# A change to a kernel

A Trainium2 kernel in raw Bass. Each change is traced through the code before it is run; then its result is given, and at the end why.

## The inputs

From the reference program:

~~~python
kernel_name = 'mk_gps_d2_gnn_r16_65ac3d'
~~~

The reference program's inputs, by name, type and shape:

~~~text
x: float32 [1250, 768]
src: int32 [21250]
dst: int32 [21250]
L0_gnn_W1: float32 [768, 768]
L0_gnn_a_src1: float32 [4, 192]
L0_gnn_a_dst1: float32 [4, 192]
L0_gnn_b1: float32 [768]
L0_gnn_W2: float32 [768, 768]
L0_gnn_a_src2: float32 [4, 192]
L0_gnn_a_dst2: float32 [4, 192]
L0_gnn_b2: float32 [768]
L0_mix_qkv_w: float32 [2304, 768]
L0_mix_qkv_b: float32 [2304]
L0_mix_proj_w: float32 [768, 768]
L0_mix_proj_b: float32 [768]
L0_mix_rf: float32 [256, 96]
L0_ffn_router_w: float32 [4, 768]
L0_ffn_router_b: float32 [4]
L0_ffn_w1: float32 [4, 768, 1536]
L0_ffn_b1: float32 [4, 1536]
L0_ffn_w2: float32 [4, 1536, 768]
L0_ffn_b2: float32 [4, 768]
L0_ffn_ln_g: float32 [768]
L0_ffn_ln_b: float32 [768]
L1_gnn_W1: float32 [768, 768]
L1_gnn_att_src1: float32 [768]
L1_gnn_att_dst1: float32 [768]
L1_gnn_b1: float32 [768]
L1_gnn_W2: float32 [768, 768]
L1_gnn_att_src2: float32 [768]
L1_gnn_att_dst2: float32 [768]
L1_gnn_b2: float32 [768]
L1_mix_Wq: float32 [768, 768]
L1_mix_bq: float32 [768]
L1_mix_Wk: float32 [768, 768]
L1_mix_bk: float32 [768]
L1_mix_Wv: float32 [768, 768]
L1_mix_bv: float32 [768]
L1_mix_Wo: float32 [768, 768]
L1_mix_bo: float32 [768]
L1_ffn_router_w: float32 [8, 768]
L1_ffn_w1: float32 [8, 128, 768]
L1_ffn_w2: float32 [8, 768, 128]
~~~

## The kernel

This version passes the check below. Parts that the changes do not touch are left out, as marked.

~~~python
import concourse.bass as bass
from concourse import mybir
from contextlib import ExitStack
F32 = mybir.dt.float32
BF16 = mybir.dt.bfloat16
U16 = mybir.dt.uint16
I32 = mybir.dt.int32
U32 = mybir.dt.uint32
ALU = mybir.AluOpType
ACT = mybir.ActivationFunctionType
AX = mybir.AxisListType.X
N, D = 1250, 768
T, NT = 125, 10
# ... lines 14 to 20 left out
TG = [(0, 4), (4, 4), (8, 2)]
PAIRS = [(2 * i, 2) for i in range(5)]
LN_GROUPS = [PAIRS, PAIRS, TG]
LN_AT = [0, 5, 10]
HALF = D // 2
# ... lines 26 to 31 left out
MH, MD, RF = 8, 96, 256
# ... lines 33 to 62 left out
def plan():
    V, A = [], []
    def turned(stage, groups=range(3)):
        A.extend(("tr", stage, g, k) for g in groups for k in range(KD))
    def gat(layer):
        heads = H0 if layer < 2 else 1
        def rows(h):
            A.extend(("p", layer, h, i, q) for i in range(2) for q in range(3))
        for what, i in front(layer):
# ... lines 72 to 75 left out
            elif what == "asrow":
                A.extend(("asrow", layer, i, q) for q in range(3))
            elif what == "rows":
                rows(i)
        if heads > 1:
            A.append(("pt", layer))
            V.extend(("acc", layer, h, b) for h in range(heads) for b in range(5))
        elif layer == 2:
# ... lines 84 to 90 stand in the diff
        for _ in range(n):
            V.append(keys.pop(0))
    for half in range(2):
        for t in range(NT):
            V.append(("v", t, half))
            some_keys(KEYS_BESIDE[half * NT + t])
    def qk(b):
        for i, x in enumerate("kq"):
# ... lines 99 to 103 left out
    for h in range(MH):
        A.extend(("pk", h, i) for i in range(5))
        A.extend(("pq", h, m, c) for m in range(2) for c in range(3))
# ... lines 107 to 109 left out
        V.extend(("num", h, i) for i in range(2))
# ... lines 111 to 162 left out
def gps_kernel(nc, w, out):
    V_LIST, A_LIST = plan()
    V_AT = {name: i for i, name in enumerate(V_LIST)}
    A_AT = {name: i for i, name in enumerate(A_LIST)}
# ... lines 167 to 175 left out
    with ctx:
        def sem(name):
            return ctx.enter_context(nc.semaphore(name))
        ARENA = 53200
        arena = ctx.enter_context(nc.sbuf_tensor("arena", [128, ARENA], F32))
# ... lines 181 to 183 left out
        def mem(at, *shape):
            n = 1
            for s in shape:
                n *= s
            assert at + n <= ARENA, (at, shape)
            v = arena[:, at:at + n]
            if len(shape) == 1:
                return v
            names = "abcd"[:len(shape)]
            return v.rearrange(f"p ({' '.join(names)}) -> p {' '.join(names)}",
                               **{k: s for k, s in zip(names[1:], shape[1:])})
        XT_AT, B_AT, C_AT, D_AT = 0, 7500, 15260, 22940
        W_AT = D_AT + 6250
        F_AT = W_AT + KD * (D + 8)
        ROW_AT = ARENA - 6 * D
        K_AT = ROW_AT - 952
        XT = mem(XT_AT, KD, N)
        Y = mem(C_AT, NT, D)
        NEG = arena[:, C_AT:C_AT + 6250].bitcast(BF16).rearrange("p (a b) -> p a b", a=NT)
        CT = arena[:, D_AT:D_AT + 6250].bitcast(U16).rearrange("p (a b) -> p a b", a=NT)
# ... lines 204 to 226 left out
        RS = small(12)
# ... lines 228 to 282 left out
        WP = mem(F_AT, KD, D)
        CS = [mem(F_AT + 4608, N), mem(F_AT + 4608 + N, N), mem(C_AT + 6250, N)]
        COUNTS = [arena[:, at:at + N].bitcast(U16).rearrange("p (a b) -> p a b", a=2)
                  for at in (F_AT + 7108, ROW_AT + N, ROW_AT + 2 * N)]
        SLOT_M = [mem(F_AT + 8358 + i * D, D) for i in range(2)]
# ... lines 288 to 290 left out
        HN_LOW, HN_HIGH = mem(F_AT + 9900, NT, 2, C0 + 1), mem(B_AT, NT, 2, C0 + 1)
        assert F_AT + 13760 <= K_AT
        HN1 = mem(B_AT, NT, D + 1)
        ET4 = [mem(F_AT + i * N, N) for i in range(4)]
        ET1 = [mem(F_AT + i * 2500, NT, 250) for i in range(2)]
        E2_AT = F_AT + 5000
        E24 = [mem(E2_AT + i * N, N) for i in range(2)]
        E21 = mem(E2_AT, NT, 250)
        SUMS = [arena[:, ROW_AT + (2 + i) * D:ROW_AT + (3 + i) * D].bitcast(BF16)[:, 0:N] for i in range(2)]
        PROW_0 = [[mem(F_AT + 7500, N), mem(B_AT + 6360, N)], [mem(B_AT + 3860 + i * N, N) for i in range(2)]]
        SCT = mem(F_AT, N)
        PROW_1 = [[mem(F_AT + 7500 + (2 * s + i) * N, N) for i in range(2)] for s in range(2)]
        PROWS = [PROW_0, PROW_1, PROW_1, PROW_1]
        ASROW_0 = [mem(C_AT + 6250, N), mem(ROW_AT, N)]
# ... lines 305 to 310 stand in the diff
                   for at, n in ((13132, C0), (13132, C0), (9216, D), (10000, D))]
        assert F_AT + 13750 <= K_AT
        def hn(layer, t, h):
            if layer == 0:
                return (HN_LOW if h < 2 else HN_HIGH)[0:T, t, h % 2, :]
            return HN4[0:T, t, h, :]
# ... lines 317 to 333 left out
        WF = [mem(F_AT + i * KD * D, KD, D) for i in range(2)]
        TE = [mem(F_AT + 9216 + i * 500, 500) for i in range(2)]
        TR = [mem(F_AT + 10216 + i * 500, 500) for i in range(2)]
        KVB = mem(F_AT + 11216, KD, 130)
# ... lines 338 to 360 left out
        GT = mem(G_AT + 7488, 3, 4, HALF)
# ... lines 362 to 366 left out
        v_filled, a_filled = sem("v_filled"), sem("a_filled")
        v_drained, a_drained = sem("v_drained"), sem("a_drained")
# ... lines 369 to 386 left out
        neg_loaded, ct_loaded = [sem(f"neg_loaded{i}") for i in range(5)], sem("ct_loaded")
        norm_row_made = sem("norm_row_made")
        wa_made, wa_kept = sem("score_weights_made"), sem("score_weights_kept")
        gw_loaded = [sem(f"gat_weight_loaded{i}") for i in range(4)]
        grow_loaded = [sem(f"gat_rows_loaded{i}") for i in range(4)]
        as_made, p_made, h_ones = sem("source_scores_made"), sem("target_scores_made"), sem("h_ones_made")
        gatb_loaded, bc_loaded = sem("gat1_bias_loaded"), sem("gat0_bias_loaded")
# ... lines 394 to 399 stand in the diff
        y_loaded = [sem(f"tiles_loaded{i}") for i in range(5)]
        y_stored = [sem(f"tiles_stored{i}") for i in range(5)]
        pooled, routed, gate_exp = sem("pooled"), sem("experts_chosen"), sem("gate_exp")
        idx_made = sem("expert_index_made")
        rw_loaded = sem("router_loaded")
# ... lines 405 to 422 left out
        dve_step, act_step, pool_step = sem("dve_step"), sem("act_step"), sem("pool_step")
# ... lines 424 to 426 left out
        def _(pe):
            count = {"V": 0, "A": 0}
            def fill(ring, name):
                at, banks, drained = (V_AT, BANKS_V, v_drained) if ring == "V" else (A_AT, BANKS_A, a_drained)
                i = at[name]
                assert i == count[ring], (name, i, count[ring])
                count[ring] += 1
                if i >= len(banks):
                    pe.wait_ge(drained, i - len(banks) + 1)
                return banks[i % len(banks)]
            def ring_of(stage, k):
                return "V" if stage == "lnf" and k % 2 else "A"
            def mm(o, lhsT, rhs, start, stop, share=False):
                return pe.matmul(o, lhsT, rhs, start=start, stop=stop, skip_group_check=share)
            def turn(stage, source, ready, groups=range(3), table=TG):
                for g in groups:
                    t0, n = table[g]
# ... lines 444 to 451 left out
            def turned(stage, g=2):
                pe.wait_ge(a_drained, A_AT[("tr", stage, g, KD - 1)] + 1)
# ... lines 454 to 475 left out
            for half in range(2):
                for t in range(NT):
                    if half == 0:
                        turn_group_of(t, "ln0", Y, lambda t: pe.wait_ge(x_normed, t + 1), PAIRS)
                    if t == 0:
                        pe.wait_ge(wv_loaded[half], 16)
                    natural_product("V", ("v", t, half), W, HALF, XT, n0=half * HALF, tile=t)
# ... lines 483 to 498 left out
            for h in range(MH):
# ... lines 500 to 514 left out
                pe.wait_ge(a_drained, A_AT[("pk", h, 4)] + 1)
# ... lines 516 to 525 left out
                pe.wait_ge(a_drained, A_AT[("pq", h, 1, 2)] + 1)
# ... lines 527 to 559 left out
            pe.wait_ge(a_drained, A_AT[("h", 0, NT - 1, 0)] + 1)
# ... lines 561 to 567 left out
                    natural_product("V", ("proj", t, half), WP, HALF, AT, n0=half * HALF, tile=t)
            def gat_front(layer):
# ... lines 570 to 575 left out
                for what, i in front(layer):
# ... lines 577 to 591 left out
                    elif what == "turned_s":
                        pe.wait_ge(a_drained, A_AT[("s", 2)] + 1)
# ... lines 594 to 608 left out
            def gat4(layer):
                gat_front(layer)
                turned_columns(layer)
                pe.wait_ge(a_drained, A_AT[("h", layer, NT - 1, 1)] + 1)
                for h in range(H0):
                    banks = [None] * 5
                    for j in range(NT):
                        n = (layer * H0 + h) * NT + j
                        pe.wait_ge(et_made, n + 1)
                        for t in range(NT):
# ... lines 619 to 621 left out
                            last = mm(o, ET4[n % 4][0:T, t * T:(t + 1) * T], hn(layer, j, h),
                                      j == 0 and t % 2 == 0, j == NT - 1, share=True)
# ... lines 624 to 631 left out
            def gat1_turned():
                gat_front(2)
                pe.wait_ge(a_drained, A_AT[("h", 2, NT - 1, 1)] + 1)
                for g in range(5):
                    pe.wait_ge(et_made, 80 + g + 1)
                    for i in range(3):
                        b = fill("V", ("acc", 2, g, i))
                        for k in range(2):
                            ch = slice((2 * i + k) * 128, (2 * i + k + 1) * 128)
                            for j in range(NT):
                                last = mm(b[:, k * 250:(k + 1) * 250], HN1[0:T, j, ch], ET1[g % 2][0:T, j, :],
                                          j == 0, j == NT - 1)
                        last.then_inc(v_filled, 1)
                        if i == 0:
                            pe.wait_ge(et_summed, g + 1)
                            b = fill("V", ("sum", g))
                            mm(b[:, 0:250], ONES[0:T, 0:1].to_broadcast([T, 128]), WSUM[g % 2][0:T],
                               True, True).then_inc(v_filled, 1)
# ... lines 650 to 665 stand in the diff
            turned("gat0")
            gat4(1)
            turn("lnf", XN, lambda t: pe.wait_ge(tile_normed, t + 1))
            pe.wait_ge(pooled, 1)
            b = fill("V", ("logits",))
            mm(b[:, 0:4], ONES[:, 0:1].to_broadcast([128, 128]), POOLC[:, 0:4], True, True).then_inc(v_filled, 1)
            for u in range(11):
                if u < 10:
                    e, c = divmod(u, 5)
                    for i in range(6):
                        if c == 0:
                            pe.wait_ge(f1_first[i] if e == 0 else f1_loaded[e], 16)
                        b = fill("A", ("f1", u, i))
                        for j in range(2):
# ... lines 680 to 682 left out
                            for k in range(KD):
                                last = mm(b[:, j * 250:(j + 1) * 250], W1[:, k, m * 128:(m + 1) * 128],
                                          XT[:, k, c * 250:(c + 1) * 250], k == 0, k == KD - 1)
                        last.then_inc(a_filled, 1)
                if u > 0:
# ... lines 688 to 690 left out
                    for i in range(4):
                        tt, half = divmod(i, 2)
                        b = fill("V", ("f2", u - 1, i))
# ... lines 694 to 713 left out
            def mixer_pair(name, p, weight, weight_sums, i, n):
                low, high = slice(0, 3), slice(3, 6)
                tile = [slice((2 * p + j) * T, (2 * p + j + 1) * T) for j in range(2)]
                xs = XS[i % 2]
                left = [XT[:, low, tile[0]], XT[:, high, tile[0]], xs[:, 3], XT[:, high, tile[1]], xs[:, 0], xs[:, 1], xs[:, 2]]
                right = [weight[:, low, 0:HALF], weight[:, high, 0:HALF], weight[:, high, HALF:], weight_sums[:, 2],
                         weight_sums[:, 0], weight_sums[:, 1], weight[:, low, HALF:]]
                bank_b, bank_c, bank_a = (fill("V", (name, p, j)) for j in "bca")
                def product(j, b, done, begin=False):
                    for k in range(3):
                        last = mm(b[0:T, 0:HALF], left[j - 1][:, k, :], right[j - 1][:, k, :], begin and k == 0, k == 2,
                                  share=True)
                    last.then_inc(done, 1)
# ... lines 727 to 744 left out
                    natural_product("V", ("v1", t, half), WF[0], HALF, XT, n0=half * HALF, tile=t)
# ... lines 746 to 771 left out
                    natural_product("V", ("proj1", t, half), WF[1], HALF, AT, n0=half * HALF, tile=t)
# ... lines 773 to 784 left out
            def down1(c):
                low, high = slice(0, 4), slice(4, 8)
                tile = [slice(0, T), slice(T, 2 * T)]
                ga, gs = GA[c % 2], GS[c % 2]
                left = [ga[:, low, tile[0]], ga[:, high, tile[0]], gs[:, 3], ga[:, high, tile[1]], gs[:, 0], gs[:, 1], gs[:, 2]]
                right = [GW2[:, low, 0:HALF], GW2[:, high, 0:HALF], GW2[:, high, HALF:], GT[:, 2], GT[:, 0], GT[:, 1],
                         GW2[:, low, HALF:]]
                bank_b, bank_c, bank_a = (fill("V", ("g2", c, i)) for i in "bca")
                n = 4 * (c - 1)
                def product(i, b, done, begin=False):
                    for e in range(4):
                        last = mm(b[0:T, 0:HALF], left[i - 1][:, e, :], right[i - 1][:, e, :], begin and e == 0, e == 3,
                                  share=True)
                    last.then_inc(done, 1)
# ... lines 799 to 835 left out
            for c in range(6):
# ... lines 837 to 851 left out
                if c > 0:
# ... lines 853 to 860 left out
                    for i in range(4):
                        tt, half = divmod(i, 2)
# ... lines 863 to 869 left out
        def _(act):
            count = [0]
            own = [0]
            def bank(name):
                i = A_AT[name]
                assert i == count[0], (name, i, count[0])
                count[0] += 1
                return BANKS_A[i % ABANKS]
            def turn(stage, into, bias=None, groups=range(3), table=TG):
                for g in groups:
                    t0, n = table[g]
                    for k in range(KD):
                        act.wait_ge(a_filled, A_AT[("tr", stage, g, k)] + 1)
                        b = bank(("tr", stage, g, k))
                        o, i = into[:, k, t0 * T:(t0 + n) * T], b[:, 0:n * T]
                        if bias is None:
                            act.activation(o, i, ACT.Copy).then_inc(a_drained, 1)
                        else:
                            act.activation(o, i, ACT.Relu, bias=bias[:, k:k + 1]).then_inc(a_drained, 1)
            def deviation(stage, g):
                t0, n = LN_GROUPS[stage][g]
                act.wait_ge(stats_made, LN_AT[stage] + g + 1)
                act.activation(STD[0:T, t0:t0 + n], VAR[0:T, t0:t0 + n], ACT.Sqrt).then_inc(std_made, 1)
            def normalise(stage, g):
                t0, n = LN_GROUPS[stage][g]
                act.wait_ge(scale_made, LN_AT[stage] - LN_AT[1] + g + 1)
                if stage == 1 and g == 0:
                    act.wait_ge(v_filled, V_AT[("acc", 1, H0 - 1, 4)] + 1)
# ... lines 898 to 911 left out
            def squares(blk):
                r = blk % 3
                low = slice(MD, 128)
# ... lines 915 to 925 left out
            for h in range(MH):
                for i in range(5):
                    act.wait_ge(a_filled, A_AT[("pk", h, i)] + 1)
                    b = bank(("pk", h, i))
                    act.activation(PK[0:T, 2 * i:2 * i + 2, :].rearrange("p a b -> p (a b)"), b[0:T, 0:2 * RF],
                                   ACT.Exp).then_inc(a_drained, 1)
                for m in range(2):
                    for c, (n0, n) in enumerate(CH):
                        act.wait_ge(a_filled, A_AT[("pq", h, m, c)] + 1)
                        b = bank(("pq", h, m, c))
                        act.activation(PQ[:, m, n0:n0 + n], b[:, 0:n], ACT.Exp).then_inc(a_drained, 1)
# ... lines 937 to 939 left out
            def rows(layer, h, parts=range(2)):
                for i in parts:
                    for q, (t0, n) in enumerate(TG):
                        act.wait_ge(a_filled, A_AT[("p", layer, h, i, q)] + 1)
                        b = bank(("p", layer, h, i, q))
                        act.activation(PROWS[layer][h % 2][i][:, t0 * T:(t0 + n) * T], b[:, 0:n * T],
                                       ACT.Copy).then_inc(a_drained, 1)
            def step4(layer, i):
# ... lines 948 to 951 left out
                if h == 0:
                    act.wait_ge(a_drained, A_AT[("p", layer, 0, 1, 2)] + 1)
# ... lines 954 to 956 left out
                if m >= 0:
# ... lines 958 to 960 left out
                    else:
                        act.wait_ge(v_filled, V_AT[("acc", ml, mh, 4)] + 1)
                act.activation(ET4[n % 4][0:T, :], PROWS[layer][h % 2][0][0:T, :], ACT.Exp, bias=ASC[0:T, h, j:j + 1])
                if n >= 2:
                    act.wait_ge(larger_made, n - 1)
                act.activation(E24[n % 2][0:T, :], PROWS[layer][h % 2][1][0:T, :], ACT.Exp,
                               bias=AS2[0:T, h, j:j + 1]).then_inc(slopes_made, 1)
            def next_input(g):
                for k in range(KD):
                    act.wait_ge(v_drained, V_AT[("acc", 2, g, k // 2)] + 1)
                    act.activation(XT[:, k, g * 250:(g + 1) * 250], TURNED[k // 2][:, k % 2, :], ACT.Relu,
                                   bias=BC[1][:, k:k + 1]).then_inc(xt_made, 1)
            def step1(layer, i):
# ... lines 974 to 980 stand in the diff
                if layer == 2 and i >= 2:
                    next_input(i - 2)
                act.wait_ge(larger_made, n)
                for j in range(NT):
                    last = act.activation(E21[0:T, j, :], PROW_1[0][1][0:T, cols], ACT.Exp, bias=AS2[0:T, 0, j:j + 1])
                last.then_inc(slopes_made, 1)
            def h_tile(layer, t, half):
                act.wait_ge(a_filled, A_AT[("h", layer, t, half)] + 1)
# ... lines 989 to 996 left out
                else:
                    o = HN1[0:T, t, half * HALF:(half + 1) * HALF]
# ... lines 999 to 1002 left out
                act.activation(o, v, ACT.Copy).then_inc(a_drained, 1)
            def asrow(layer, h):
                for q, (t0, n) in enumerate(TG):
                    act.wait_ge(a_filled, A_AT[("asrow", layer, h, q)] + 1)
                    b = bank(("asrow", layer, h, q))
                    act.activation(ASROWS[layer][h % 2][:, t0 * T:(t0 + n) * T], b[:, 0:n * T],
                                   ACT.Copy).then_inc(a_drained, 1)
# ... lines 1010 to 1012 left out
            act.wait_ge(a_filled, A_AT[("ast",)] + 1)
            act.activation(AST[0:H0 * NT], bank(("ast",))[0:H0 * NT, 0:T], ACT.Copy).then_inc(a_drained, 1)
            def gat(layer):
# ... lines 1016 to 1020 left out
                done = 0
                for what, i in front(layer):
                    if what == "h":
                        h_tile(layer, *i)
                    elif what == "s":
                        n0, n = CH[i]
                        act.wait_ge(a_filled, A_AT[("s", i)] + 1)
                        act.activation(SCT[0:2 * H0, n0:n0 + n], bank(("s", i))[0:2 * H0, 0:n], ACT.Copy).then_inc(a_drained, 1)
                    elif what == "turned_s":
                        act.wait_ge(a_filled, A_AT[("turned_s", 0)] + 1)
                        act.activation(SC2[0:T], bank(("turned_s", 0))[0:T, 0:2 * H0 * NT].rearrange(
                            "p (t a h) -> p a h t", t=NT, a=2), ACT.Copy).then_inc(a_drained, 1)
# ... lines 1033 to 1036 left out
                    else:
                        step(layer, i)
                        done = i + 1
                if layer < 2:
                    act.wait_ge(a_filled, A_AT[("pt", layer)] + 1)
                    b = bank(("pt", layer))
                    act.activation(PT[0:(H0 - 1) * NT].rearrange("p a b -> p (a b)"), b[0:(H0 - 1) * NT, 0:2 * T],
                                   ACT.Copy).then_inc(a_drained, 1)
# ... lines 1045 to 1056 left out
            def turn_lnf(g):
                t0, n = TG[g]
                for k in range(0, KD, 2):
                    act.wait_ge(a_filled, A_AT[("tr", "lnf", g, k)] + 1)
                    b = bank(("tr", "lnf", g, k))
                    act.activation(XT[:, k, t0 * T:(t0 + n) * T], b[:, 0:n * T], ACT.Copy,
                                   accum_out=POOL3[:, k, g:g + 1]).then_inc(a_drained, 1)
# ... lines 1064 to 1076 left out
            for u in range(10):
# ... lines 1078 to 1083 left out
                for i in range(6):
                    act.wait_ge(a_filled, A_AT[("f1", u, i)] + 1)
# ... lines 1086 to 1090 left out
                    last.then_inc(a_drained, 1)
# ... lines 1092 to 1166 left out
        def _(dve):
            count = [0]
            own = [0]
            def bank(name):
                i = V_AT[name]
                assert i == count[0], (name, i, count[0])
                count[0] += 1
                return BANKS_V[i % VBANKS]
            def step(ins):
                ins.then_inc(dve_step, 1)
                own[0] += 1
                return own[0]
            def after(n):
                if n > 0:
                    dve.wait_ge(dve_step, n)
            def now(ins):
                after(step(ins))
# ... lines 1184 to 1192 left out
            def scale(stage, g):
                t0, n = LN_GROUPS[stage][g]
# ... lines 1195 to 1202 left out
            def normalise_x(g):
                t0, n = PAIRS[g]
# ... lines 1205 to 1272 left out
            def qk(blk):
                g, r = divmod(blk, 3)
                part = slice(32 * r, 32 * r + 32)
                low = slice(MD, 128)
                def fold(i, c):
                    n0, n = CH[c]
                    cols = slice(n0, n0 + n)
                    t, t3 = ((QT, QT3), (KT, KT3))[i]
# ... lines 1281 to 1388 left out
            def maximum(layer, h, t):
# ... lines 1390 to 1393 left out
                elif t == 0:
                    dve.wait_ge(a_drained, A_AT[("asrow", layer, h, 2)] + 1)
# ... lines 1396 to 1410 left out
                dve.scalar_tensor_tensor(P2C[0:T, h], ADC[0:T, h], SLOPE, EM[0:T, h], ALU.mult,
                                         ALU.subtract).then_inc(p_made, 1)
            def source_scores(layer):
                hs = slice(0, H0 if layer < 2 else 1)
                dve.wait_ge(a_drained, A_AT[("turned_s", 0) if layer == 1 else ("h", layer, NT - 1, 0)] + 1)
# ... lines 1416 to 1430 left out
            def gat4(layer):
# ... lines 1432 to 1434 left out
                def drain_head(h):
                    for k in range(5):
                        dve.wait_ge(v_filled, V_AT[("acc", layer, h, k)] + 1)
# ... lines 1438 to 1446 left out
                        if h == 0:
                            dve.wait_ge(y_loaded[k], 32)
# ... lines 1449 to 1459 left out
                        dve.wait_ge(v_drained, count[0])
# ... lines 1461 to 1470 left out
                for i in range(H0 * NT):
                    n = layer * H0 * NT + i
                    h, j = divmod(i, NT)
                    et = ET4[n % 4][0:T]
                    dve.wait_ge(slopes_made, n + 1)
                    dve.tensor_tensor(et, et, E24[n % 2][0:T], ALU.max).then_inc(larger_made, 1)
                    dve.wait_ge(larger_made, n + 1)
                    dve.scalar_tensor_tensor(et, et, 1.0, CT[0:T, j, :], ALU.min, ALU.mult).then_inc(et_made, 1)
                    if h > 0 and j == 1:
                        drain_head(h - 1)
                    if layer == 1 and h > 0 and 3 <= j < 8:
                        dve.wait_ge(v_drained, V_AT[("acc", layer, h - 1, 4)] + 1)
                        after(own[0])
                        for t in (2 * j - 6, 2 * j - 5):
                            step(dve.bn_stats(STATS4[0:T, t, h - 1, :], Y[0:T, t, (h - 1) * C0:h * C0]))
                    if (layer, i) == (0, 25):
                        dve.wait_ge(gw_loaded[1], 208)
                        dve.tensor_copy(WS8[:, :, 0:2 * H0], WA1S).then_inc(wa_made, 1)
                drain_head(H0 - 1)
            def gat1(layer):
                gat_front(layer)
# ... lines 1492 to 1511 stand in the diff
                        if t in (5, 7):
                            scale(2, t // 6)
                    if g == 4:
                        scale(2, 2)
                def drain_turned(g):
                    dve.wait_ge(v_filled, V_AT[("sum", g)] + 1)
                    b0 = bank(("acc", 2, g, 0))
                    if g > 0:
                        dve.wait_ge(v_drained, V_AT[("acc", 2, g - 1, 2)] + 1)
                    now(dve.reciprocal(WRCP, bank(("sum", g))[:, 0:250]))
                    if g > 0:
                        dve.wait_ge(xt_made, KD * g)
                    for i in range(3):
                        dve.wait_ge(v_filled, V_AT[("acc", 2, g, i)] + 1)
                        b = b0 if i == 0 else bank(("acc", 2, g, i))
                        dve.tensor_tensor(TURNED[i], b[:, 0:500].rearrange("p (a b) -> p a b", a=2),
                                          WRCP.unsqueeze(1).to_broadcast([128, 2, 250]), ALU.mult).then_inc(v_drained, 1)
# ... lines 1529 to 1537 stand in the diff
                        dve.wait_ge(larger_made, n)
                        et = ET1[(g - 1) % 2][0:T]
                        dve.scalar_tensor_tensor(et, et, 1.0, CT[0:T, :, (g - 1) * 250:g * 250], ALU.min,
                                                 ALU.mult).then_inc(et_made, 1)
                        if layer == 2:
                            dve.wait_ge(et_made, n)
                            dve.tensor_reduce(WSUM[(g - 1) % 2][0:T], et.rearrange("p a b -> p b a"), AX,
                                              ALU.add).then_inc(et_summed, 1)
                    if g > 1:
                        drain(g - 2)
                    if g < 5:
                        larger(n, g)
                    if layer == 2 and g == 2:
                        score_weights(3, range(KD))
                drain(4)
            gat4(0)
            gat4(1)
            for g, (t0, n) in enumerate(TG):
                for k in range(1, KD, 2):
                    dve.wait_ge(v_filled, V_AT[("tr", "lnf", g, k)] + 1)
                    b = bank(("tr", "lnf", g, k))
                    dve.tensor_scalar(XT[:, k, t0 * T:(t0 + n) * T], b[:, 0:n * T], 1.0, 0.0, ALU.mult, ALU.add,
                                      accum_out=POOL3[:, k, g:g + 1]).then_inc(v_drained, 1)
            dve.wait_ge(rw_loaded, 32)
            dve.wait_ge(v_drained, count[0])
            dve.wait_ge(a_drained, A_AT[("tr", "lnf", 2, KD - 2)] + 1)
# ... lines 1564 to 1569 left out
            dve.wait_ge(v_drained, count[0])
# ... lines 1571 to 1587 left out
            dve.tensor_tensor(LV[:, 1:2], LV[:, 1:2], LV[:, 0:1], ALU.subtract).then_inc(routed, 1)
# ... lines 1589 to 1602 left out
            def clamp(u, i):
                dve.wait_ge(a_drained, A_AT[("f1", u, i)] + 1)
# ... lines 1605 to 1623 left out
            def pair_output(c):
                dve.wait_ge(v_drained, count[0])
# ... lines 1626 to 1665 left out
            for u in range(11):
# ... lines 1667 to 1682 left out
                if u > 0:
# ... lines 1684 to 1686 left out
                    for i in range(4):
                        tt, half = divmod(i, 2)
# ... lines 1689 to 1701 left out
            def weight_sums(w, o):
                w11, w12, w21, w22 = (w[:, 3 * i:3 * i + 3, j * HALF:(j + 1) * HALF] for i in range(2) for j in range(2))
# ... lines 1704 to 1709 left out
            def x_sum(i, part):
                p, o = (i if i < 5 else i - 4), XS[i % 2]
                a11, a12, a21, a22 = (XT[:, 3 * k:3 * k + 3, (2 * p + j) * T:(2 * p + j + 1) * T] for j in range(2) for k in range(2))
# ... lines 1713 to 1727 left out
            def mixer_pair(name, p, n, o, bias, sums_of, elus):
                bank_b, bank_c, bank_a = (bank((name, p, j)) for j in "bca")
                shape = (lambda v: v) if name == "k1" else (lambda v: v.rearrange("p (a b) -> p a b", a=3))
                def first(b, tt, h, done):
# ... lines 1732 to 1841 left out
            wide = lambda x: x[0:T].unsqueeze(2).to_broadcast([T, NT, E1])
# ... lines 1843 to 1870 left out
            def gated_sums(c):
                a, s = GA[c % 2], GS[c % 2]
                a11, a12, a21, a22 = (a[:, 4 * j:4 * j + 4, i * T:(i + 1) * T] for i in range(2) for j in range(2))
# ... lines 1874 to 1877 left out
            def drain_parts(c):
# ... lines 1879 to 1881 left out
                bank_b, bank_c, bank_a = (bank(("g2", c, i)) for i in "bca")
# ... lines 1883 to 1908 left out
            for c in range(6):
# ... lines 1910 to 1935 left out
                if c == 1:
                    dve.wait_ge(gw2_loaded, 16)
                    w11, w12, w21, w22 = (GW2[:, 4 * i:4 * i + 4, j * HALF:(j + 1) * HALF] for i in range(2) for j in range(2))
# ... lines 1939 to 1941 left out
                    for i in range(4):
                        tt, half = divmod(i, 2)
# ... lines 1944 to 2005 left out
        def _(sp):
# ... lines 2007 to 2109 left out
            for k in range(2):
                sp.wait_ge(added[k], 16 * (EC // 2))
            def count_load(j):
                if j >= 3:
                    sp.wait_ge(count_summed, j - 2)
# ... lines 2115 to 2119 left out
            def source_row(layer, h):
                if h > 1:
                    sp.wait_ge(max_done, layer * H0 + h - 1)
                row = as_dram[layer, h * NT:(h + 1) * NT, :].rearrange("t q -> (t q)").rearrange("(o n) -> o n", o=1)
                load(ASROWS[layer][h % 2][0:T], row.to_broadcast([T, N]), asrow_loaded[h % 2])
            def beside_projection(t):
                for j in COUNTS_BESIDE.get(t, ()):
                    count_load(j)
                if t == 0:
                    sp.wait_ge(a_drained, A_AT[("ast",)] + 1)
# ... lines 2130 to 2132 left out
            def behind_projection(t):
                if t == 4:
                    sp.wait_ge(as_saved, 16)
                    sp.wait_ge(v_drained, V_AT[("mask", NT - 1, 2)] + 1)
# ... lines 2137 to 2140 left out
            sp.wait_ge(v_drained, V_AT[("mask", NT - 1, 2)] + 1)
            tile_load(ct_dram, CT.rearrange("p a b -> p (a b)"), mask_saved)
            tile_load(neg_dram, NEG.rearrange("p a b -> p (a b)"), mask_saved)
            sp.wait_ge(mask_saved, 64)
            af(("h", 0, NT - 1, 1))
            load(WS8[:, :, 2 * H0:], w["gat1_w"], gw_loaded[1])
            def target_rows(layer, between=lambda: None):
                sp.wait_ge(a_drained, A_AT[("pt", layer)] + 1)
                for i in range(2):
                    load(prow_dram[layer][i], PT[0:(H0 - 1) * NT, i, :], prow_saved)
                sp.wait_ge(prow_saved, 32 * (layer + 1))
                for h in range(1, H0):
                    if h == 2:
                        between()
                    if h > 1:
                        sp.wait_ge(slopes_made, (layer * H0 + h - 1) * NT)
# ... lines 2157 to 2168 left out
            sp.wait_ge(wa_made, 2)
            row_load(0, "ffn0_b", frow_loaded)
            sp.wait_ge(a_drained, A_AT[("s", 2)] + 1)
            load(as_dram[1].rearrange("(a t) q -> a (t q)", a=H0), SCT[0:H0], as_saved)
            sp.wait_ge(as_saved, 32)
            for h in range(H0):
                source_row(1, h)
            sp.wait_ge(max_done, 2 * H0)
            target_rows(1, lambda: tiles_load(res[XMID0]))
            for i in range(5):
                sp.wait_ge(v_drained, V_AT[("acc", 1, H0 - 1, i)] + 1)
                tiles_store(res[X1], i)
            sp.wait_ge(idx_made, 1)
# ... lines 2182 to 2192 left out
            for i in range(5):
                sp.wait_ge(y_stored[i], 32)
# ... lines 2195 to 2202 left out
            def mixer_load(t):
                if t == 7:
                    sp.wait_ge(act_made, 10)
# ... lines 2206 to 2211 left out
            residual(1, res[X1], SLOT_F, res[X2], mixer_load, lambda t: sp.wait_ge(pair_normed, t + 1))
# ... lines 2213 to 2218 left out
            tile_load(CT.rearrange("p a b -> p (a b)"), ct_dram, ct_loaded)
# ... lines 2220 to 2228 left out
            load(WS[:, :, 2:], w["gat3_w"], gw_loaded[3])
            sp.wait_ge(max_done, 2 * H0 + 2)
            tiles_load(res[XMID1])
            for i in range(5):
                if i == 3:
# ... lines 2234 to 2240 stand in the diff
                sp.wait_ge(y_stored[i], 64)
            def gate_rows(t):
                if t == 1:
                    sp.wait_ge(gate_rows_made, 1)
                    load(gates_dram, GATE_ROWS[0:NT * E1], gate_rows_saved)
                    sp.wait_ge(gate_rows_saved, 16)
# ... lines 2247 to 2282 left out
    for i, (layer, n) in enumerate(((0, 1), (0, 2), (1, 1), (1, 2))):
# ... lines 2284 to 2303 left out
~~~

## The check

Each version is built for the chip and then run in the instruction-level simulator with its race detector on. The run must end, and the outputs must be finite and agree with the reference within bounds. A version can fail by a data race, a semaphore race, a deadlock, NaN or inf, wrong values, a read of memory that it has not written, or a refusal by the build. The simulator fills memory that was never written with NaN and refuses most reads of bytes that still belong to an earlier tile. The race detector takes semaphore waits and drains, with what follows from them, as order. Queue order serves between TensorE's matmuls and transposes, except in the row-tile case below; on another engine it does not order a compute instruction's write after an earlier compute instruction's read, whatever the distance. It also counts as data races, when nothing orders them, two engines on one PSUM bank and 32-partition quadrant, reads included; two matmuls from different row tiles of one tiling mode into one bank and quadrant; and two Pool instructions in which different Q7 cores both read or both write the same 16 partitions, the cores being counted from each operand's start partition. A wait on an engine's compute instruction covers its earlier compute instructions. Most reads of SBUF or PSUM bytes last written under another tensor's name are refused, padding included.

## Change 1, to the kernel above

~~~diff
--- before.py
+++ after.py
@@ -84,7 +84,7 @@
             for g in range(5):
                 V.extend((("acc", 2, g, 0), ("sum", g), ("acc", 2, g, 1), ("acc", 2, g, 2)))
         else:
-            V.extend(("acc", layer, g, i) for g in range(5) for i in range(4))
+            V.extend(("acc", layer, g, i) for g in range(5) for i in "bca")
     turned("ln0", range(5))
     keys = [("key", i) for i in range(NKEY)]
     def some_keys(n):
@@ -305,6 +305,9 @@
         ASROW_1 = [mem(F_AT + 12500, N), mem(F_AT + 3750, N)]
         ASROWS = [ASROW_0, ASROW_1, ASROW_1, ASROW_1]
         TURNED = [mem(C_AT + 6250, 2, 250), mem(C_AT + 6750, 2, 250), mem(F_AT + 11536, 2, 250)]
+        HNT = [mem(XT_AT + i * 1925, 5, HALF + 1) for i in range(3)] + [mem(W_AT, 5, HALF + 1)]
+        ES0, ES1, ES3 = (mem(W_AT + 1925 + i * 625, 5, T) for i in range(3))
+        RAW = mem(ROW_AT + D, 3, HALF + 1)
         WSUM = [ROW[3][:, i * 250:(i + 1) * 250] for i in range(2)]
         WRCP = mem(C_AT + 7250, 250)
         WA_PART = [[mem(F_AT + at + i * n, n) for i in range(2)]
@@ -394,6 +397,8 @@
         as_saved, asrow_loaded = sem("source_rows_saved"), [sem(f"source_rows_loaded{i}") for i in range(2)]
         prow_saved, prow_turned = sem("target_rows_saved"), sem("target_rows_turned")
         prow_loaded = [sem(f"target_rows_loaded{i}") for i in range(2)]
+        hn_sums, weight_sums_made = sem("hn_sums_made"), sem("weights_summed_in_blocks")
+        spread_filled, spread_read = sem("spread_parts_filled"), sem("spread_parts_read")
         slopes_made, larger_made = sem("slopes_made"), sem("larger_made")
         et_made, et_used = sem("weights_made"), sem("weights_used")
         et_summed, xt_made = sem("weights_summed"), sem("next_input_made")
@@ -650,16 +655,36 @@
             def gat1(layer):
                 gat_front(layer)
                 pe.wait_ge(a_drained, A_AT[("h", layer, NT - 1, 1)] + 1)
+                low, high = slice(0, 5), slice(5, 10)
+                tile = [slice(0, T), slice(T, 2 * T)]
+                n = HALF + 1
+                col = [slice(0, n), slice(HALF, D + 1)]
+                right = [HN1[0:T, low, col[0]], HN1[0:T, high, col[0]], HN1[0:T, high, col[1]],
+                         HNT[2][0:T], HNT[0][0:T], HNT[1][0:T], HNT[3][0:T]]
                 for g in range(5):
-                    pe.wait_ge(et_made, 80 + (layer - 2) * 5 + g + 1)
-                    for tt in range(2):
-                        for p in range(2):
-                            b = fill("V", ("acc", layer, g, 2 * tt + p))
-                            n = HALF + p
-                            for j in range(NT):
-                                last = mm(b[0:T, 0:n], ET1[g % 2][0:T, j, tt * T:(tt + 1) * T],
-                                          HN1[0:T, j, p * HALF:p * HALF + n], j == 0, j == NT - 1)
-                            last.then_inc(v_filled, 1)
+                    et = ET1[g % 2]
+                    left = [et[0:T, low, tile[0]], et[0:T, high, tile[0]], ES3[0:T], et[0:T, high, tile[1]],
+                            ES0[0:T], ES1[0:T], et[0:T, low, tile[1]]]
+                    bank_b, bank_c, bank_a = (fill("V", ("acc", layer, g, i)) for i in "bca")
+                    def product(i, b, done, begin=False):
+                        for e in range(5):
+                            last = mm(b[0:T, 0:n], left[i - 1][:, e, :], right[i - 1][:, e, :], begin and e == 0, e == 4,
+                                      share=True)
+                        last.then_inc(done, 1)
+                    pe.wait_ge(weight_sums_made, g + 1)
+                    product(1, bank_a, spread_filled, True)
+                    if g == 0:
+                        pe.wait_ge(hn_sums, 1)
+                    product(5, bank_b, spread_filled, True)
+                    pe.wait_ge(spread_read, 4 * g + 1)
+                    product(6, bank_a, spread_filled)
+                    pe.wait_ge(spread_read, 4 * g + 2)
+                    product(3, bank_b, v_filled)
+                    pe.wait_ge(spread_read, 4 * g + 3)
+                    product(7, bank_a, spread_filled)
+                    product(2, bank_c, v_filled, True)
+                    pe.wait_ge(spread_read, 4 * g + 4)
+                    product(4, bank_a, v_filled)
             gat4(0)
             pe.wait_ge(v_drained, V_AT[("acc", 0, H0 - 1, 4)] + 1)
             turn("gat0", Y, lambda t: None)
@@ -974,7 +999,7 @@
                 n = 80 + (layer - 2) * 5 + i
                 act.wait_ge(a_drained, A_AT[("p", layer, 0, 1, 2)] + 1)
                 if i >= 2:
-                    act.wait_ge(v_filled, V_AT[("acc", layer, i - 2, layer if layer == 2 else 3)] + 1)
+                    act.wait_ge(v_filled, V_AT[("acc", layer, i - 2, 2 if layer == 2 else "a")] + 1)
                 cols = slice(i * 250, (i + 1) * 250)
                 for j in range(NT):
                     act.activation(ET1[i % 2][0:T, j, :], PROW_1[0][0][0:T, cols], ACT.Exp, bias=ASC[0:T, 0, j:j + 1])
@@ -1492,20 +1517,69 @@
                 def larger(n, g):
                     dve.wait_ge(slopes_made, n + 1)
                     dve.tensor_tensor(ET1[g % 2][0:T], ET1[g % 2][0:T], E21[0:T], ALU.max).then_inc(larger_made, 1)
-                def drain_group(g):
-                    for tt in range(2):
-                        t = 2 * g + tt
-                        dve.wait_ge(v_filled, V_AT[("acc", layer, g, 2 * tt)] + 1)
-                        b0 = bank(("acc", layer, g, 2 * tt))
-                        dve.wait_ge(v_filled, V_AT[("acc", layer, g, 2 * tt + 1)] + 1)
-                        b1 = bank(("acc", layer, g, 2 * tt + 1))
-                        r = RS[0:T, 2 * tt:2 * tt + 1]
-                        now(dve.reciprocal(r, b1[0:T, HALF:HALF + 1]))
-                        for p, b in enumerate((b0, b1)):
-                            o = Y[0:T, t, p * HALF:(p + 1) * HALF]
-                            dve.wait_ge(y_loaded[g], 64)
-                            dve.scalar_tensor_tensor(o, b[0:T, 0:HALF], r, o, ALU.mult, ALU.add).then_inc(v_drained, 1)
-                        dve.wait_ge(v_drained, count[0])
+                def weights(n, g):
+                    dve.wait_ge(larger_made, n + 1)
+                    et = ET1[g % 2][0:T]
+                    dve.scalar_tensor_tensor(et, et, 1.0, CT[0:T, :, g * 250:(g + 1) * 250], ALU.min,
+                                             ALU.mult).then_inc(et_made, 1)
+                def block_sums(n, g):
+                    dve.wait_ge(et_made, n + 1)
+                    et = ET1[g % 2][0:T]
+                    a11, a12, a21, a22 = (et[:, 5 * j:5 * j + 5, i * T:(i + 1) * T] for i in range(2) for j in range(2))
+                    now(dve.tensor_tensor(ES0[0:T], a21, a22, ALU.add))
+                    step(dve.tensor_tensor(ES1[0:T], ES0[0:T], a11, ALU.subtract))
+                    now(dve.tensor_tensor(a21, a11, a21, ALU.subtract))
+                    dve.tensor_tensor(ES3[0:T], a12, ES1[0:T], ALU.subtract).then_inc(weight_sums_made, 1)
+                def feature_sums(tiles):
+                    lo, hi = slice(tiles[0], tiles[1]), slice(5 + tiles[0], 5 + tiles[1])
+                    w11, w12 = HN1[0:T, lo, 0:HALF + 1], HN1[0:T, lo, HALF:]
+                    w21, w22 = HN1[0:T, hi, 0:HALF + 1], HN1[0:T, hi, HALF:]
+                    t0, t1, t2, t3 = (x[0:T, lo] for x in HNT)
+                    step(dve.tensor_tensor(t3, w22, w12, ALU.subtract))
+                    now(dve.tensor_tensor(t1, w22, t0, ALU.subtract))
+                    now(dve.tensor_tensor(t2, w21, t1, ALU.subtract))
+                def spread(g):
+                    n = 85 + g + 1
+                    bank_b, bank_c, bank_a = (bank(("acc", layer, g, i)) for i in "bca")
+                    y = [[Y[0:T, 2 * g + tt, p * HALF:(p + 1) * HALF] for p in range(2)] for tt in range(2)]
+                    r00, r11, r01 = (RAW[0:T, i] for i in range(3))
+                    r = [RS[0:T, 2 * tt:2 * tt + 1] for tt in range(2)]
+                    wide = slice(0, HALF + 1)
+                    def part(i):
+                        dve.wait_ge(spread_filled, 4 * g + i)
+                    part(1)
+                    dve.tensor_copy(r00, bank_a[0:T, wide]).then_inc(spread_read, 1)
+                    part(2)
+                    dve.tensor_copy(r11, bank_b[0:T, wide]).then_inc(spread_read, 1)
+                    part(3)
+                    dve.tensor_copy(r01, bank_a[0:T, wide]).then_inc(spread_read, 1)
+                    if g < 4:
+                        larger(n, g + 1)
+                    dve.wait_ge(spread_read, 4 * g + 3)
+                    dve.wait_ge(v_filled, V_AT[("acc", layer, g, "b")] + 1)
+                    dve.tensor_tensor(r01, r01, bank_b[0:T, wide], ALU.add).then_inc(v_drained, 1)
+                    if g < 4:
+                        weights(n, g + 1)
+                    part(4)
+                    dve.tensor_tensor(r11, r11, bank_a[0:T, wide], ALU.add).then_inc(spread_read, 1)
+                    if g < 4:
+                        block_sums(n, g + 1)
+                    dve.wait_ge(v_drained, V_AT[("acc", layer, g, "b")] + 1)
+                    dve.wait_ge(spread_read, 4 * g + 4)
+                    step(dve.reciprocal(r[0], r01[:, HALF:HALF + 1]))
+                    now(dve.reciprocal(r[1], r11[:, HALF:HALF + 1]))
+                    dve.wait_ge(y_loaded[g], 64)
+                    step(dve.scalar_tensor_tensor(y[0][1], r01[:, 0:HALF], r[0], y[0][1], ALU.mult, ALU.add))
+                    step(dve.scalar_tensor_tensor(y[1][1], r11[:, 0:HALF], r[1], y[1][1], ALU.mult, ALU.add))
+                    dve.wait_ge(v_filled, V_AT[("acc", layer, g, "c")] + 1)
+                    dve.tensor_tensor(r00, r00, bank_c[0:T, wide], ALU.add).then_inc(v_drained, 1)
+                    dve.wait_ge(v_drained, V_AT[("acc", layer, g, "c")] + 1)
+                    now(dve.scalar_tensor_tensor(y[0][0], r00[:, 0:HALF], r[0], y[0][0], ALU.mult, ALU.add))
+                    dve.wait_ge(v_filled, V_AT[("acc", layer, g, "a")] + 1)
+                    dve.scalar_tensor_tensor(y[1][0], bank_a[0:T, 0:HALF], r[1], y[1][0],
+                                             ALU.mult, ALU.add).then_inc(v_drained, 1)
+                    dve.wait_ge(v_drained, count[0])
+                    for t in (2 * g, 2 * g + 1):
                         stats(t, Y[0:T, t, :])
                         if t in (3, 7, 9):
                             variance(stats_made, *TG[t // 4])
@@ -1529,9 +1603,22 @@
                         if i == 0:
                             dve.wait_ge(v_drained, count[0] - 1)
                             dve.engine_nop().then_inc(v_drained, 1)
-                drain = drain_turned if layer == 2 else drain_group
-                if layer == 2:
-                    dve.wait_ge(ct_loaded, 32)
+                if layer == 3:
+                    dve.wait_ge(a_drained, A_AT[("h", 3, 4, 1)] + 1)
+                    step(dve.tensor_tensor(HNT[0][0:T], HN1[0:T, 0:5, HALF:], HN1[0:T, 0:5, 0:HALF + 1], ALU.subtract))
+                    larger(85, 0)
+                    weights(85, 0)
+                    block_sums(85, 0)
+                    dve.wait_ge(a_drained, A_AT[("h", 3, 8, 1)] + 1)
+                    feature_sums((0, 4))
+                    dve.wait_ge(a_drained, A_AT[("h", 3, 9, 1)] + 1)
+                    feature_sums((4, 5))
+                    dve.engine_nop().then_inc(hn_sums, 1)
+                    for g in range(5):
+                        spread(g)
+                    return
+                drain = drain_turned
+                dve.wait_ge(ct_loaded, 32)
                 for g in range(6):
                     n = 80 + (layer - 2) * 5 + g
                     if g > 0:
@@ -2234,7 +2321,7 @@
                     sp.wait_ge(et_made, 90)
                     load(GW1, w["ffn1_w1"], gw1_loaded)
                     load(RWT, w["ffn1_rw"], grw_loaded)
-                sp.wait_ge(v_drained, V_AT[("acc", 3, i, 3)] + 1)
+                sp.wait_ge(v_drained, V_AT[("acc", 3, i, "a")] + 1)
                 tiles_store(res[X3], i)
             load(GW2, w["ffn1_w2"], gw2_loaded)
             for i in range(5):
~~~

### Trace

1. The hunks in order.
 - Plan: layer 3 goes from four V-ring entries a group (0..3) to three, "b", "c", "a".
 - Buffers: `HNT[0..2]` at XT_AT + 0, 1925, 3850; `HNT[3]` at W_AT; `ES0, ES1, ES3` at W_AT + 1925, 2550, 3175; `RAW` at ROW_AT + D.
 - Four semaphores: `hn_sums`, `weight_sums_made`, `spread_filled`, `spread_read`.
 - PE `gat1`: seven block products per group in three banks.
 - Act `step1`: the reuse wait moves to "a".
 - DVE: `drain_group` gives way to `weights`, `block_sums`, `feature_sums`, `spread`; a layer-3 branch is added.
 - SP: the store wait moves to "a".

2. Algebra. a11 is low sources/tile 0, a12 high/tile 0, a21 low/tile 1, a22 high/tile 1. `block_sums` gives ES0 = a21+a22, ES1 = ES0−a11, a21 := a11−a21, ES3 = a12−ES1. HNT gives t0 = w12−w11, t1 = w22−t0, t2 = w21−t1, t3 = w22−w12. Bank a accumulates P1, then P6, P7, P4; bank b P5, then P3; bank c P2. r00 = P1+P2 = C11; r01 = (P1+P6)+(P5+P3) = C12; r11 = P5+(P1+P6+P7) = C22; bank a ends as C21, since P4 uses w21−t1. The signs agree. Column 384 of C12 and C22 is HN1 column 768, so the two reciprocals use the same column as the removed code's `b1[0:T, HALF:HALF + 1]`. The values are right if the operands are intact.

3. Ring order and counters. The plan emits b, c, a; PE increments `v_filled` on products 3 (b), 2 (c), 4 (a), and DVE increments `v_drained` on r01, r00, y[1][0] in that order. For g = 0, `spread_filled` reaches 1, 2, 3, 4 at products 1, 5, 6, 7; `spread_read` reaches 1..4 at the r00, r11, r01 copies and the r11 addition. For g = 2 the waits are 9..12, for g = 4 they are 17..20. All agree.

4. Does PE write a bank while DVE reads it? Product 6 into a waits for `spread_read` 4g+1 (the r00 copy of a); product 3 into b waits 4g+2; product 7 waits 4g+3; product 4 waits 4g+4. DVE reads after `part(i)` or the matching `v_filled`. Each pair is separated. The starting flag is used once per bank, and three separate banks hold the three open groups, as the Trainium skill's PSUM page requires of `first_mm`.

5. Is there a cycle? `block_sums(n, g + 1)` comes after `part(4)` of g and after the fourth `spread_read`, so PE's products 2 and 4 of g are free to run. PE's next group waits for `weight_sums_made` g+2, which that call supplies. Act's step for g+1 waits only on group g−1's "a". No cycle appears.

6. Are ES buffers overwritten while PE uses them? Before `block_sums(g+1)`, DVE has waited for product 5 (part 2), product 6 (part 3) and product 3 (`v_filled` b). Product 7 reads ET1[g % 2], the other buffer. These reads are done.

7. DVE against itself. r01 and r11 additions follow `wait_ge(spread_read, 4 * g + 3)`; the reciprocals follow waits on b's drain and on 4g+4; the last `v_drained` wait covers Y before `stats`. RAW's next copy follows the `now` on y[0][0], which covers the earlier reads. In `block_sums`, ES1 is covered by the `now` on a21. Sound.

8. Who else uses the bytes of HNT? `XT = mem(XT_AT, KD, N)` spans 0..7499, with channel block k at 1250k. HNT[0] is 5 × 385 = 1925 words, 0..1924: all of XT[:, 0, :] and columns 0..674 of k = 1, on partitions 0..124. `next_input` writes XT in layer 2 with the bias `BC[1]` and Relu, under `xt_made`: this is the input of layer 3's feature products. The layer-3 h products contract over every k, so each tile t reads XT[:, 0, t·125:(t+1)·125].

9. The branch's first write is:
 `dve.wait_ge(a_drained, A_AT[("h", 3, 4, 1)] + 1)`
 `step(dve.tensor_tensor(HNT[0][0:T], ...))`
 This wait shows that tile 4's second half was evacuated. Does it show that tile 9's product has read XT? The later waits for ("h", 3, 8, 1) and ("h", 3, 9, 1) come after this write, as the code places them. PE must precede Act's drain of a product, but a drain of tile 4 orders nothing about PE's second-half reads for tiles 5..9. Ring depth cannot supply it either: V uses at least five banks (the `banks` list of gat4), leaving at most three of the eight for A, so tile 9 need not already be finished in the usual tile order.

10. Could `gat_front(3)` on DVE close it? `source_scores` waits for `("h", layer, NT - 1, 0)`, the first half of tile 9. That leaves the second halves, which still read all of XT. `gat_front` and `front` are partly left out, and an unseen wait on a later A entry could cover them; the graded waits on halves of tiles 4, 8 and 9 indicate second halves still arriving. On the printed lines, nothing orders HNT[0]'s write after PE's second-half reads for tiles 5..9.

11. The next writes repeat the pattern. After only ("h", 3, 8, 1), `feature_sums((0, 4))` writes HNT[1] words 1925..3464, which include XT k = 1, tile 9 at 2375..2499. HNT[3] and ES0..ES3 lie at W_AT..W_AT+3799, the weight region ahead of F_AT; whether `WS`, loaded with `gat3_w`, is there is on an omitted line. The write on XT suffices without it.

12. Remaining places. RAW takes words 768..1922 of the row area, below WSUM in ROW[3]; what the rows hold is left out. SP's GW1 load after `et_made` 90 may share bytes with the new operands; G_AT is left out. SP's store after "a" covers c and b, which drain earlier.

13. Weighing: the product scheme, counters and banks hold. The forecast failure is the write of HNT[0] over XT, ordered only after tile 4, against PE's layer-3 reads for later tiles. That is an unordered access pair on SBUF, met before the first spread product; corrupted features would follow from it, but the detector should report the race first. The remaining doubt is an unseen wait in `gat_front`.

Verdict before the run: it fails with a data race (chance of passing: 24 in 100).

### Result

The version failed with a data race.

~~~text
RaceCondition: Single-core race (core 0)
WRITE(arena) without proper synchronization with prior op READ(arena) which is PE instruction #4985, but this WRITE is only synchronized with PE instructions through #4984.
Prior Instruction I-6212 :  PE Matmult wait:S[a_drained]>=387 out=[dt.float32@psum_set+3584:[[4096, 125], [1, 384]]] in=[dt.float32@arena_set+29576:[[53200, 128], [1, 384]], dt.float32@arena_set+625:[[53200, 128], [1, 125]]] start_tensor_calc=True stop_tensor_calc=False tile_size=(128, 128) tile_position=(0, 0) 
Current Instruction I-13684 : DVE TensorTensor wait:S[a_drained]>=389 out=[dt.float32@arena_set:[[53200, 125], [1, 1925]]] in=[dt.float32@arena_set+7884:[[53200, 125], [769, 5], [1, 385]], dt.float32@arena_set+7500:[[53200, 125], [769, 5], [1, 385]]] op=AluOpType.subtract  update:S[dve_step]++1
~~~

## Trying a fix

Steps 8, 9 and 11 found it. PE #4985 reads XT tile 5 (arena+625) and weights at W_AT + 386; the DVE write waits only for `a_drained` 389. Every write into XT or W_AT, including HNT[1..3] and `block_sums`, must wait for ("h", 3, 9, 1).

~~~diff
--- before.py
+++ after.py
@@ -1605,13 +1605,10 @@
                             dve.engine_nop().then_inc(v_drained, 1)
                 if layer == 3:
-                    dve.wait_ge(a_drained, A_AT[("h", 3, 4, 1)] + 1)
-                    step(dve.tensor_tensor(HNT[0][0:T], HN1[0:T, 0:5, HALF:], HN1[0:T, 0:5, 0:HALF + 1], ALU.subtract))
                     larger(85, 0)
                     weights(85, 0)
+                    dve.wait_ge(a_drained, A_AT[("h", 3, NT - 1, 1)] + 1)
+                    step(dve.tensor_tensor(HNT[0][0:T], HN1[0:T, 0:5, HALF:], HN1[0:T, 0:5, 0:HALF + 1], ALU.subtract))
                     block_sums(85, 0)
-                    dve.wait_ge(a_drained, A_AT[("h", 3, 8, 1)] + 1)
-                    feature_sums((0, 4))
-                    dve.wait_ge(a_drained, A_AT[("h", 3, 9, 1)] + 1)
-                    feature_sums((4, 5))
+                    feature_sums((0, 5))
                     dve.engine_nop().then_inc(hn_sums, 1)
                     for g in range(5):
~~~

The drain of tile 9's second half follows all feature products, so XT and the weights are then free. `larger` and `weights` touch only ET1, so they stay ahead of the wait; Act's step 1 needs `larger_made` 86 and may precede that drain, so a deadlock is avoided. No count changes. The remaining risk is an unseen user of the W_AT or ROW bytes, which the first race could have hidden. Chance of passing: 76 in 100.

The patched version passed the check.

The pass bears out that one drain clears the early writes to XT and W; it was not run on a chip. This cures the fault, giving up the overlap of `HNT[0]`, `block_sums(85, 0)` and the first `feature_sums` call with the last products. "touch only ET1" is false: `larger` also reads E21 and `weights` reads CT. "No count changes" is false too: one call of `feature_sums` in place of two makes three fewer increments of `dve_step`, which `own[0]` follows. Act's order before the drain was a guess at left-out lines. Keeping both calls ahead of the wait was not tested alone.

## Why change 1 failed

The rule, from the message, is that a wait orders only the instructions at or before the one it counts. A drain of one tile's product shows nothing about reads that PE issues after that product.

Before the change the bytes needed no such wait: `drain_group` wrote `RS` and `Y`, not XT or the weight region.

The Trainium skill's architecture page calls unsynchronised concurrent access by independent engines a real hazard; a chip could multiply overwritten features for tiles 5 to 9 (not run).

The trace in hindsight. The forecast was right; steps 8 to 10 decided it. One statement is false: step 5, "waits only on group g−1's "a"", since `step1` also has `act.wait_ge(larger_made, n)` and an `a_drained` wait; no cycle follows.

The result settles step 10's doubt: no unseen wait covers tile 5. It also points to three A banks: index 389 waiting for 387. Step 11's doubt is likely settled: weights are read at W_AT + 386, so the early `block_sums` write to ES0 also lay in the weight region. Step 11's second place, `feature_sums((0, 4))` over tile 9, was not reported by a run of its own; the patched version puts it behind tile 9's drain as well. Steps 9 and 10 rested partly on left-out lines.

To carry over. When scratch is laid over a matmul's input and its wait is graded by output tile, check that the wait covers the last matmul reading those bytes, not just the tiles whose results the writer needs.
